# A change to a kernel

A Trainium2 kernel in raw Bass. Each change is traced through the code before it is run; then its result is given, and at the end why.

## The inputs

From the reference program:

~~~python
kernel_name = 'mk_xattn_ffn_d2_seqx_r8_94c3e8'
~~~

The reference program's inputs, by name, type and shape:

~~~text
x: float32 [2, 512, 128]
ctx_1024: float32 [2, 77, 128]
fside_Bx16_0: float32 [2, 16]
L0_xattn_ln1_w: float32 [128]
L0_xattn_ln1_b: float32 [128]
L0_xattn_ln2_w: float32 [128]
L0_xattn_ln2_b: float32 [128]
L0_xattn_Wq: float32 [128, 1024]
L0_xattn_Wkv: float32 [128, 2048]
L0_xattn_Wout: float32 [1024, 128]
L0_ffn_Ws: float32 [128, 8]
L0_ffn_bs: float32 [8]
L0_ffn_W1: float32 [8, 128, 512]
L0_ffn_b1: float32 [8, 512]
L0_ffn_W2: float32 [8, 512, 128]
L0_ffn_b2: float32 [8, 128]
L1_xattn_Wq: float32 [128, 128]
L1_xattn_bq: float32 [128]
L1_xattn_Wk: float32 [128, 128]
L1_xattn_bk: float32 [128]
L1_xattn_Wv: float32 [128, 128]
L1_xattn_bv: float32 [128]
L1_ffn_router_weight: float32 [32, 128]
L1_ffn_router_bias: float32 [32]
L1_ffn_gate_w: float32 [32, 64, 128]
L1_ffn_up_w: float32 [32, 64, 128]
L1_ffn_down_w: float32 [32, 128, 64]
L1_ffn_shared_gate_w: float32 [128, 128]
L1_ffn_shared_up_w: float32 [128, 128]
L1_ffn_shared_down_w: float32 [128, 128]
~~~

## The kernel

This version passes the check below. Parts that the changes do not touch are left out, as marked.

~~~python
from contextlib import ExitStack
import concourse.bass as bass
from concourse import mybir
ALU = mybir.AluOpType
ACT = mybir.ActivationFunctionType
X = mybir.AxisListType.X
F32 = mybir.dt.float32
BF16 = mybir.dt.bfloat16
I32 = mybir.dt.int32
F32R = mybir.dt.float32r
P = 128
B = 2
T = 8
TB = T // B
N = T * P
J = 77
BJ = B * J
H, DH = 16, 64
PAIRS = H // 2
JM, JR = 64, J - 64
RG = 8 * JR
NC = PAIRS + 2
HB = [6, 6, 4]
E0, F0 = 8, 512
FC = F0 // P
# ... lines 26 to 28 left out
E1, I1 = 32, 64
NG, GE = 4, 8
CH = E1 * I1 // P
CHS = CH + 1
LEAD = 6
NHU, NHW = LEAD + 2, 3
EPS = 1e-5
def block_kernel(nc, x, ctx, ctx_t, cols, f_pair, f_head, row, w_kv, wq_t, w_out, w1, w2, b2, l1w, gate, up, down,
                 out):
    es = ExitStack()
    with es:
        def sb(name, shape, dt=F32):
            return es.enter_context(nc.sbuf_tensor(name, shape, dt))
        def sem(name):
            return es.enter_context(nc.semaphore(name))
        ps = es.enter_context(nc.psum_tensor("ps", [P, 8, 512], F32))
        def bank(b, a=0, n=512, p=P):
            return ps[0:p, b, a:a + n]
        def bank16(b):
            return ps[:, b, :].bitcast(BF16)
        xs = sb("xs", [P, T, P])
        z = sb("z", [P, T, P])
        zT = sb("zT", [P, N])
        st = sb("st", [P, T, 6])
# ... lines 53 to 60 stand in the diff
        ones16 = sb("ones16", [P, P], BF16)
        ones_row = sb("ones_row", [1, P])
        tri16 = sb("tri16", [P, P], BF16)
# ... lines 64 to 67 left out
        esel = sb("esel", [3 * E1, CH * P], BF16)
# ... lines 69 to 72 left out
        cl = sb("cl", [P, 6 + E0 * FC])
        fp = sb("fp", [2, 2 * PAIRS])
        fh = sb("fh", [H, B])
        rw = sb("rw", [P, E0 + P + E1])
        bs_b, bv_b, rb_b = rw[:, 0:E0], rw[:, E0:E0 + P], rw[:, E0 + P:E0 + P + E1]
        wk = sb("wk", [P, H * DH])
        wv = sb("wv", [P, H * DH])
        wqT = sb("wqT", [P, PAIRS, P])
# ... lines 81 to 88 stand in the diff
        def part_of(at, size, pattern, dt=F32, **dims):
            return region[:, at:at + size].bitcast(dt).rearrange(pattern, **dims)
        stc = sb("stc", [J, B, 6])
        mvc = sb("mvc", [J, B, 2])
        rstdc = sb("rstdc", [J, B])
        zc = sb("zc", [J, B, P])
        xnT = sb("xnT", [P, BJ])
        scl = sb("scl", [P, PAIRS, B])
# ... lines 97 to 103 stand in the diff
        sm1 = sb("sm1", [P, 2, H])
        rc1 = sb("rc1", [P, 2, H])
        pe_ = part_of(0, 2 * H * J, "p (s h j) -> p s h j", s=2, h=H)
        pn = part_of(2 * H * J, 2 * H * J, "p (s k) -> p s k", s=2)
        pT = part_of(4 * H * J, 2 * NC * P, "p (s c q) -> p s c q", s=2, c=NC)
# ... lines 109 to 124 left out
        S = part_of(0, T * E0 * P // 2, "p (t e s) -> p t e s", BF16, t=T, e=E0)
# ... lines 126 to 152 left out
        wp = sb("wp", [P, TB, 3, E1], BF16)
        wT = sb("wT", [3 * E1, N], BF16)
        W = TB * P
        first = ExitStack()
        with first:
            gs = first.enter_context(nc.sbuf_tensor("gs", [P, CHS * P], F32))
            us = first.enter_context(nc.sbuf_tensor("us", [P, CHS * P], F32))
            M = first.enter_context(nc.sbuf_tensor("M", [P, B, H, J], F32))
# ... lines 161 to 177 stand in the diff
        consts_ready = sem("consts_ready")
        moe_consts_ready = sem("moe_consts_ready")
        dve_step = sem("dve_step")
# ... lines 181 to 183 left out
        ln_stats = sem("ln_stats")
        ln_rstd = sem("ln_rstd")
# ... lines 186 to 192 left out
        kT_ready = sem("kT_ready")
        v_done = sem("v_done")
        vmain_ready = sem("vmain_ready")
        vrem_ready = sem("vrem_ready")
        vzero = sem("vzero")
        wks_ready = sem("wks_ready")
        ks_done = sem("ks_done")
        ks_read = sem("ks_read")
        crp_ready = sem("crp_ready")
        crow_ready = sem("crow_ready")
        zT_done = sem("zT_done")
        zT_ready = sem("zT_ready")
        m_done = sem("m_done")
        m_even = sem("m_even")
        m_odd = sem("m_odd")
        u_done = sem("u_done")
        u_main = sem("u_main")
        u_rem = sem("u_rem")
        s_done = sem("s_done")
        sub_done = sem("sub_done")
# ... lines 213 to 217 left out
        pv_done = sem("pv_done")
        x1_ready = sem("x1_ready")
# ... lines 220 to 241 left out
        h_done = sem("h_done")
        hg_ready = sem("hg_ready")
        y_done = sem("y_done")
# ... lines 245 to 250 stand in the diff
        s1_done = sem("s1_done")
        p1s_ready = sem("p1s_ready")
# ... lines 253 to 273 left out
        block = es.enter_context(nc.Block())
        @block.sync
# ... lines 276 to 298 stand in the diff
                  .then_inc(stored, 16)
            sp.wait_ge(stored, 16 * B)
        @block.gpsimd
        def _(pool):
            steps = [0]
            def link(ins):
                steps[0] += 1
                ins.then_inc(pool_step, 1)
                pool.wait_ge(pool_step, steps[0])
            g = nc.gpsimd
            link(g.memset(ident[:], 0.0))
            link(g.affine_select(out=ident[:], in_=ident[:], compare_op=ALU.not_equal, fill=1.0, base=0,
                                 pattern=[[-1, P]], channel_multiplier=1))
            link(g.memset(pair_sel[:], 1.0))
            link(g.affine_select(out=pair_sel[:], in_=pair_sel[:], compare_op=ALU.is_ge, fill=0.0, base=0,
                                 pattern=[[1, P]], channel_multiplier=-DH))
# ... lines 315 to 338 stand in the diff
            g.iota(slot_no[:], [[1, P]], base=1, channel_multiplier=0, allow_small_or_imprecise_dtypes=True)
            g.iota(digit_i[:], [[1, NM]], base=1, channel_multiplier=0)
            link(g.memset(earlier[:], 1.0))
            g.affine_select(out=earlier[:], in_=earlier[:], compare_op=ALU.is_gt, fill=0.0, base=0,
# ... lines 343 to 356 stand in the diff
                pool.wait_ge(exp_done, 2 * i + 2)
                if i >= 2:
                    pool.wait_ge(t_done, 3 * (i - 1))
                for j0, nj, at in ((0, JM, 0), (JM, JR, H * JM)):
                    ins = g.tensor_tensor(pn[:, s, at:at + H * nj].rearrange("p (h j) -> p h j", h=H),
# ... lines 362 to 368 stand in the diff
                link(g.tensor_copy(zp[:, part], src[:]))
                link(g.tensor_tensor(zr[:], src[:], zp[:, part], ALU.subtract))
            g.tensor_copy(zp[:, 2], zr[:]).then_inc(zp_ready, 1)
            pool.wait_ge(pr_ready, 1)
            for part in range(2):
                src = pr[:] if part == 0 else prr[:, 0]
                link(g.tensor_copy(prp[:, :, :, part], src))
                link(g.tensor_tensor(prr[:, 0], src, prp[:, :, :, part], ALU.subtract))
            g.tensor_copy(prp[:, :, :, 2], prr[:, 0]).then_inc(prp_ready, 1)
            for whole, hi, lo, name in ((gs, gate_hi, gate_lo, "gate"), (us, up_hi, up_lo, "up")):
# ... lines 379 to 387 stand in the diff
                g.tensor_tensor(z_lo[:, r], zT[:, r], z_hi[:, r].bitcast(F32), ALU.subtract).then_inc(zlo_ready, 1)
        @block.scalar
# ... lines 390 to 423 stand in the diff
                a.activation(pe_[:, s, 0:12, :], pe_[:, s, 0:12, :], ACT.Exp).then_inc(exp_done, 1)
                act.wait_ge(sub_done, 2 * i + 2)
                a.activation(pe_[:, s, 12:16, :], pe_[:, s, 12:16, :], ACT.Exp).then_inc(exp_done, 1)
            def evac(i):
                s = i % 2
                if i >= 2:
                    act.wait_ge(pv_done, i - 1)
                for k in range(3):
                    act.wait_ge(t_done, 3 * i + k + 1)
                    if k < 2:
                        a.activation(pT[:, s, 4 * k:4 * k + 4, :], bank(3 + k).rearrange("p (c q) -> p c q", c=4),
                                     ACT.Copy).then_inc(pT_ready, 1)
                    else:
# ... lines 437 to 452 stand in the diff
                act.wait_ge(st_done, t + 1)
                a.activation(ST[:, t].rearrange("p e s -> p (e s)"), bank16(3 + t % 2), ACT.Copy)\
                 .then_inc(ST_ready, 1)
            act.wait_ge(gather_done, 1)
            for half in range(2):
                a.activation(xin[:, 4 * half:4 * half + 4, :], bank(half).rearrange("p (e s) -> p e s", e=4),
                             ACT.Copy).then_inc(xin_ready, 1)
            for e in range(E0):
# ... lines 461 to 463 left out
                for f in range(FC):
                    ins = a.activation(hg[:, e % 2, f, :], bank(5 + e % 2, P * f, P), ACT.Gelu_apprx_tanh,
                                       bias=cl[:, 6 + FC * e + f:7 + FC * e + f])
# ... lines 467 to 472 left out
            for b in range(B):
                act.wait_ge(p1T_done, b + 1)
                a.activation(p1T[:, b], bank(3 + 3 * b, 0, TB * P, J), ACT.Copy).then_inc(p1T_ready, 1)
            for b in range(B):
                zcopy(b, 3)
                a.activation(z_hi[:, 512 * b:512 * b + 512], bank(b), ACT.Copy).then_inc(zhi_ready, 1)
# ... lines 479 to 494 left out
        def _(pe):
            mm = nc.tensor.matmul
            tr = nc.tensor.transpose
            pe.wait_ge(consts_ready, 1)
            pe.wait_ge(ld["fp"], 16)
            mm(bank(7, 0, 16), pair_sel[:], fp[:], start=True, stop=True).then_inc(fexp_done, 1)
# ... lines 501 to 506 left out
            pe.wait_ge(ld["wk"], 16)
            for k in range(3):
                for c in range(3 * k, min(3 * k + 3, PAIRS)):
                    ins = mm(bank(k, BJ * (c - 3 * k), BJ), wk[:, P * c:P * c + P], xnT[:], start=True, stop=True)
# ... lines 511 to 574 stand in the diff
            def turn(i):
                s = i % 2
                pe.wait_ge(nrm_done, i + 1)
                if i == 0:
                    pe.wait_ge(u_main, 4)
                    pe.wait_ge(u_rem, 1)
                else:
                    pe.wait_ge(pT_ready, 3 * i)
                for k in range(3):
                    for c in range(4 * k, min(4 * k + 4, NC)):
                        if c < PAIRS:
                            ins = tr(bank(3 + k, P * (c % 4), P), pn[:, s, P * c:P * c + P], ident[:])
                        else:
                            q = c - PAIRS
                            ins = tr(bank(5, P * q, P, RG), pn[:, s, H * JM + RG * q:H * JM + RG * q + RG], ident[:])
                    ins.then_inc(t_done, 1)
            def attend(i):
                s, b = i % 2, i // TB
                if i >= 2:
                    pe.wait_ge(x1_ready, i - 1)
                for c in range(NC):
                    if c % 4 == 0:
                        pe.wait_ge(pT_ready, 3 * i + c // 4 + 1)
# ... lines 598 to 609 stand in the diff
            for b in range(B):
                ins = mm(bank(4, P * b, P, J), cT[:, J * b:J * b + J], l1vT, start=True, stop=True)
            ins.then_inc(l1v_done, 1)
# ... lines 613 to 620 stand in the diff
            ins.then_inc(lg_done, 1)
            for k in range(SEARCH):
# ... lines 623 to 629 left out
            for k in range(T - 1):
                for w in range(2):
                    mm(rank[:, w, k + 1:T, :], ones16[:],
                       ge[:, w, k, :].unsqueeze(1).broadcast_to([P, T - 1 - k, E0]),
                       start=False, stop=(k == T - 2), skip_group_check=True)
            for t in range(T):
                ins = mm(bank(7, 64, E0), ones16[:], ge[:, 0, t, :], start=(t == 0), stop=(t == T - 1))
# ... lines 637 to 642 stand in the diff
                    for part in range(3):
                        ins = mm(bank(half), zp[:, part, t, :],
                                 S[:, t, 4 * half:4 * half + 4, :].rearrange("p e s -> p (e s)"),
                                 start=(t == 0 and part == 0), stop=(t == T - 1 and part == 2))
# ... lines 647 to 656 left out
            def expert_h(e):
                if e == 0:
                    pe.wait_ge(ld["w1"], 16)
# ... lines 660 to 665 left out
            def expert_y(e):
                if e == 0:
                    pe.wait_ge(ld["w2"], 16)
# ... lines 669 to 698 left out
            for b in range(B):
                pe.wait_ge(zT_ready, 5 + b)
# ... lines 701 to 710 left out
            for b in range(B):
                pe.wait_ge(p1T_ready, b + 1)
                for t in range(TB):
                    ins = mm(bank(5 + 2 * b, P * t, P), p1T[:, b, P * t:P * t + P], v1[:, b, :], start=True, stop=True)
                ins.then_inc(pv1_done, 1)
            for b in range(B):
                trans_half(b, b, 3 * T + 4 * b + 4)
# ... lines 718 to 724 stand in the diff
                for t in range(TB):
                    q = TB * b + t
                    ins = mm(bank(7, E1 * q, E1), zT[:, P * q:P * q + P], rwT, start=True, stop=True)
# ... lines 728 to 761 left out
            def down_mm(n):
                b, c = divmod(n, CHS)
                if c < CH:
                    pe.wait_ge(hw_ready, CH * b + c + 1)
# ... lines 766 to 771 left out
                mm(bank(6), dn[:, P * c:P * c + P], rhs, start=(c == 0), stop=(c == CH)).then_inc(dn_done, 1)
# ... lines 773 to 793 left out
        def _(dve):
            v = nc.vector
            steps = [0]
            def link(ins):
                steps[0] += 1
                ins.then_inc(dve_step, 1)
                dve.wait_ge(dve_step, steps[0])
            def stats(t0, t1):
                for t in range(t0, t1):
                    ins = v.bn_stats(st[:, t, :], xs[:, t, :])
                link(ins)
                for t in range(t0, t1):
                    ins = v.bn_aggr(mv[:, t, :], st[:, t, :])
                return ins
            def norm(t0, t1, r):
                for t in range(t0, t1):
                    v.tensor_scalar(z[:, t, :], xs[:, t, :], mv[:, t, 0:1], r[:, t:t + 1], ALU.subtract, ALU.mult)\
                     .then_inc(z_ready, 1)
            dve.wait_ge(ld["ctx"], 16)
# ... lines 813 to 819 left out
            dve.wait_ge(ctx_stats, 1)
            for b in range(B):
# ... lines 822 to 845 stand in the diff
                c0, c1_ = 3 * k, min(3 * k + 3, PAIRS)
# ... lines 847 to 859 stand in the diff
                    for c in range(2):
                        pp = (2 * k + c) % 4
# ... lines 862 to 877 stand in the diff
                    return ps[:, 0:2, 0:6 * J].rearrange("p k (h j) -> p k h j", j=J)
                return ps[:, 2:3, 0:4 * J].rearrange("p k (h j) -> p k h j", j=J)
            def submax(i):
                s = i % 2
                for g, (a, b) in enumerate(SG):
                    dve.wait_ge(s_done, 2 * i + g + 1)
# ... lines 884 to 888 left out
                    v.tensor_tensor(pe_[:, s, a:b, :].rearrange("p (k h) j -> p k h j", k=k), sbank(g),
                                    mx1[:, s, a:b].rearrange("p (k h) -> p k h", k=k).unsqueeze(3)
                                    .broadcast_to([P, k, h, J]), ALU.subtract).then_inc(sub_done, 1)
# ... lines 892 to 896 left out
            def resid(i):
                dve.wait_ge(pv_done, i + 1)
                v.tensor_tensor(xs[:, i, :], xs[:, i, :], bank(6 + i % 2, 0, P), ALU.add).then_inc(x1_ready, 1)
# ... lines 900 to 917 stand in the diff
            dve.wait_ge(ld["row"], 16)
            v.tensor_tensor(v1[:], bank(4, 0, 2 * P, J).rearrange("p (b d) -> p b d", b=B),
                            bv_b[0:J].unsqueeze(1).broadcast_to([J, B, P]), ALU.add).then_inc(l1v_ready, 1)
# ... lines 921 to 928 stand in the diff
            link(ins)
            link(v.memset(best[:], 0.0))
# ... lines 931 to 935 left out
            v.tensor_tensor(lg[:], lg[:], bt(sm8[:, 0, :]), ALU.subtract).then_inc(lgs_ready, 1)
# ... lines 937 to 939 left out
            v.tensor_tensor(pr[:], lg[:], bt(sm8[:, 2, :]), ALU.mult).then_inc(pr_ready, 1)
# ... lines 941 to 975 left out
            dve.wait_ge(ld["b2"], 16)
            for e in range(E0):
# ... lines 978 to 986 left out
                v.tensor_tensor(yp[:, s, 2], y3[:], yp[:, s, 1], ALU.subtract).then_inc(yp_ready, 1)
            for b in range(B):
                dve.wait_ge(sc_done, 2 * (E0 - 1) + b + 1)
                link(v.tensor_tensor(xs[:, TB * b:TB * b + TB, :], xs[:, TB * b:TB * b + TB, :],
                                     bank(3 + b).rearrange("p (t d) -> p t d", t=TB), ALU.add))
# ... lines 992 to 998 stand in the diff
                dve.wait_ge(s1_done, b + 1)
                s1 = bank(2 + 2 * b, 0, TB * J).rearrange("p (t j) -> p t j", t=TB)
# ... lines 1001 to 1007 left out
            for b in range(B):
                dve.wait_ge(pv1_done, b + 1)
                for t in range(TB):
                    q = TB * b + t
                    ins = v.scalar_tensor_tensor(out=xs[:, q, :], in0=bank(5 + 2 * b, P * t, P),
                                                 scalar=sm4[:, b, 2, t:t + 1], in1=xs[:, q, :], op0=ALU.mult,
                                                 op1=ALU.add)
                ins.then_inc(x3_ready, 1)
# ... lines 1016 to 1022 stand in the diff
                dve.wait_ge(sig_ready, b + 1)
                link(v.tensor_tensor(sf[:], sc[:, b], rb_b.unsqueeze(1).broadcast_to([P, TB, E1]), ALU.add))
# ... lines 1025 to 1065 left out
            def route_weights(b):
# ... lines 1067 to 1078 left out
                v.tensor_tensor(wp[:, :, 2, :], r1[:], wp[:, :, 1, :], ALU.subtract).then_inc(wp_ready, 1)
            def mul_up(n):
# ... lines 1081 to 1084 left out
                v.tensor_tensor(hu[:, n % NHU, :], sg[:, n % 2, :], bank(2 + n % 2), ALU.mult).then_inc(hu_ready, 1)
            def mul_w(n):
# ... lines 1087 to 1094 left out
                v.tensor_tensor(hw[:, m % NHW, :], hu[:, n % NHU, :], bank(4 + m % 2), ALU.mult).then_inc(hw_ready, 1)
            def add_out(b):
                dve.wait_ge(yt_done, b + 1)
                v.tensor_tensor(xs[:, TB * b:TB * b + TB, :], xs[:, TB * b:TB * b + TB, :],
                                bank(7).rearrange("p (t d) -> p t d", t=TB), ALU.add).then_inc(yo_ready, 1)
# ... lines 1100 to 1103 left out
            for n in range(len(ROUTE), B * CHS + LEAD):
                if n >= LEAD:
                    mul_w(n - LEAD)
                    if n - LEAD == CH:
                        dve.wait_ge(dn_done, CHS)
# ... lines 1109 to 1115 left out
            dve.wait_ge(dn_done, B * CHS)
# ... lines 1117 to 1158 left out
~~~

## The check

Each version is built for the chip and then run in the instruction-level simulator with its race detector on. The run must end, and the outputs must be finite and agree with the reference within bounds. A version can fail by a data race, a semaphore race, a deadlock, NaN or inf, wrong values, a read of memory that it has not written, or a refusal by the build. The simulator fills memory that was never written with NaN and refuses most reads of bytes that still belong to an earlier tile.

## Change 1, to the kernel above

~~~diff
--- before.py
+++ after.py
@@ -53,8 +53,6 @@
         mv = sb("mv", [P, T, 2])
         veps = sb("veps", [P, T])
         rstd = sb("rstd", [P, T])
-        rsq = sb("rsq", [P, T])
-        rstd2 = sb("rstd2", [P, T])
         neghalf = sb("neghalf", [P, T])
         ident = sb("ident", [P, P])
         ident16 = sb("ident16", [P, P], BF16)
@@ -81,8 +79,6 @@
         lw = sb("lw", [P, 3 * P + E1 + E0])
         l1q, l1kT, l1vT, rwT = lw[:, 0:P], lw[:, P:2 * P], lw[:, 2 * P:3 * P], lw[:, 3 * P:3 * P + E1]
         rwS = lw[:, 3 * P + E1:3 * P + E1 + E0]
-        w1s = sb("w1s", [P, E0, F0])
-        w2s = sb("w2s", [P, E0, FC, P])
         b2s = sb("b2s", [P, E0, P])
         dn = sb("dn", [P, CHS * P])
         region = sb("region", [P, 2 * T * E0 * P // 2])
@@ -97,7 +93,7 @@
         wks = sb("wks", [P, H])
         cr = sb("cr", [H, 3, B, J])
         crp = sb("crp", [H, 3, B, J], BF16)
-        crow = sb("crow", [3, B, H, J], BF16)
+        crow = sb("crow", [3, H, B, J], BF16)
         vmain = part_of(0, PAIRS * B * P, "p (c b k) -> p c b k", c=PAIRS, b=B)
         vrem = part_of(PAIRS * B * P, 2 * B * 5 * RG, "p (q b k) -> p q b k", q=2, b=B)
         mx1 = sb("mx1", [P, 2, H])
@@ -161,17 +157,23 @@
             U = first.enter_context(nc.sbuf_tensor("U", [P, B, NC, P], F32))
             kT = first.enter_context(nc.sbuf_tensor("kT", [P, PAIRS, B, J], F32))
             wo = first.enter_context(nc.sbuf_tensor("wo", [P, PAIRS, P], F32))
+            M_hi = first.enter_context(nc.sbuf_tensor("M_hi", [P, B, H, J], F32R))
+            M_lo = first.enter_context(nc.sbuf_tensor("M_lo", [P, B, H, J], F32R))
+            zq_hi = first.enter_context(nc.sbuf_tensor("zq_hi", [P, N], F32R))
+            zq_lo = first.enter_context(nc.sbuf_tensor("zq_lo", [P, N], F32R))
         gate_lo = sb("gate_lo", [P, CHS * P], F32R)
         up_lo = sb("up_lo", [P, CHS * P], F32R)
         gate_hi = sb("gate_hi", [P, CHS * P], F32R)
         up_hi = sb("up_hi", [P, CHS * P], F32R)
         z_hi = sb("z_hi", [P, N], F32R)
         z_lo = sb("z_lo", [P, N], F32R)
-        spare = sb("spare", [P, B * H * J + B * NC * P + BJ * PAIRS + PAIRS * P - 2 * CHS * P - 2 * N])
+        w1s = sb("w1s", [P, E0, F0])
+        w2s = sb("w2s", [P, E0, FC, P])
         hu = part_of(0, NHU * W, "p (s q) -> p s q", s=NHU)
         hw = part_of(NHU * W, NHW * W, "p (s q) -> p s q", s=NHW)
         sg = part_of((NHU + NHW) * W, 2 * W, "p (s q) -> p s q", s=2)
         yT = region[:, (NHU + NHW + 2) * W:(NHU + NHW + 3) * W]
+        UB = [7, 3, 4, 6]
         ld = {k: sem("ld_" + k) for k in ("x", "ctx", "ctx_t", "cols", "fp", "fh", "row", "wk", "wv", "wq", "wo",
                                           "l1w", "w1", "w2", "b2", "gate", "up", "down")}
         pool_step = sem("pool_step")
@@ -245,6 +247,12 @@
         yp_ready = sem("yp_ready")
         sc_done = sem("sc_done")
         gate_split = sem("gate_split")
+        mhi_ready = sem("mhi_ready")
+        mlo_ready = sem("mlo_ready")
+        zqhi_ready = sem("zqhi_ready")
+        zqlo_ready = sem("zqlo_ready")
+        ident16_ready = sem("ident16_ready")
+        esel_ready = sem("esel_ready")
         zhi_ready = sem("zhi_ready")
         zlo_ready = sem("zlo_ready")
         x2_ready = sem("x2_ready")
@@ -276,23 +284,24 @@
         def _(sp):
             sp.dma_start(c_nat[:], ctx.rearrange("b j d -> j b d")).then_inc(ld["ctx"], 16)
             sp.dma_start(cl[:], cols).then_inc(ld["cols"], 16)
-            sp.dma_start(fp[:], f_pair).then_inc(ld["fp"], 16)
-            sp.dma_start(xs[:], x).then_inc(ld["x"], 16)
             sp.dma_start(wqT[:], wq_t.rearrange("(c p) d -> p c d", p=P)).then_inc(ld["wq"], 16)
+            sp.dma_start(wv[:], w_kv[:, H * DH:2 * H * DH]).then_inc(ld["wv"], 16)
             sp.dma_start(fh[:], f_head).then_inc(ld["fh"], 16)
+            sp.dma_start(wo[:], w_out.rearrange("(c p) d -> p c d", p=P)).then_inc(ld["wo"], 16)
+            sp.dma_start(rw[:], row.broadcast_to([P, E0 + P + E1])).then_inc(ld["row"], 16)
+            sp.wait_ge(crp_ready, 1)
+            for part in range(3):
+                sp.dma_start(crow[part:part + 1, :, :, :], crp[:, part, :, :]).then_inc(crow_ready, 16)
             sp.dma_start(cT[:], ctx_t).then_inc(ld["ctx_t"], 16)
             sp.dma_start(lw[:], l1w).then_inc(ld["l1w"], 16)
-            sp.wait_ge(crp_ready, 1)
-            for part in range(3):
-                for b in range(B):
-                    sp.dma_start(crow[part:part + 1, b, :, :], crp[:, part, b, :]).then_inc(crow_ready, 16)
-            sp.dma_start(rw[:], row.broadcast_to([P, E0 + P + E1])).then_inc(ld["row"], 16)
-            sp.dma_start(w1s[:], w1.rearrange("p (e f) -> p e f", e=E0)).then_inc(ld["w1"], 16)
-            sp.dma_start(w2s[:], w2.rearrange("p (e c d) -> p e c d", e=E0, c=FC)).then_inc(ld["w2"], 16)
             sp.dma_start(b2s[:].rearrange("p e d -> p (e d)"), b2.broadcast_to([P, E0 * P])).then_inc(ld["b2"], 16)
             sp.dma_start(gs[:], gate).then_inc(ld["gate"], 16)
             sp.dma_start(us[:], up).then_inc(ld["up"], 16)
             sp.dma_start(dn[:], down).then_inc(ld["down"], 16)
+            sp.wait_ge(s_done, 2 * T)
+            sp.wait_ge(pv_done, T)
+            sp.dma_start(w1s[:], w1.rearrange("p (e f) -> p e f", e=E0)).then_inc(ld["w1"], 16)
+            sp.dma_start(w2s[:], w2.rearrange("p (e c d) -> p e c d", e=E0, c=FC)).then_inc(ld["w2"], 16)
             for b in range(B):
                 sp.wait_ge(yo_ready, b + 1)
                 sp.dma_start(out[b].rearrange("(t p) d -> p t d", p=P), xs[:, TB * b:TB * b + TB, :])\
@@ -315,24 +324,25 @@
             link(g.affine_select(out=pair_sel[:], in_=pair_sel[:], compare_op=ALU.is_ge, fill=0.0, base=DH - 1,
                                  pattern=[[-1, P]], channel_multiplier=DH))
             link(g.memset(neghalf[:], -0.5))
-            g.tensor_copy(ident16[:], ident[:])
             g.memset(ones_row[:], 1.0)
             g.memset(ones16[:], 1.0).then_inc(consts_ready, 1)
             pool.wait_ge(ctx_stats, 1)
             link(g.tensor_scalar(rstdc[:], mvc[:, :, 1], EPS, None, ALU.add))
             g.tensor_tensor(rstdc[:], rstdc[:], neghalf[0:J, 0:B], ALU.pow).then_inc(ctx_rstd, 1)
             g.memset(vmain, 0.0)
+            g.memset(vrem, 0.0).then_inc(vzero, 1)
             def ln(a, b, count):
                 pool.wait_ge(ln_stats, count)
                 link(g.tensor_scalar(veps[:, a:b], mv[:, a:b, 1], EPS, None, ALU.add))
                 return g.tensor_tensor(rstd[:, a:b], veps[:, a:b], neghalf[:, a:b], ALU.pow)
-            link(ln(0, T, 1))
-            link(g.tensor_tensor(rsq[:], rstd[:], rstd[:], ALU.mult))
-            link(g.tensor_tensor(rsq[:], rsq[:], mv[:, :, 1], ALU.mult))
-            link(g.tensor_scalar(rsq[:], rsq[:], EPS, None, ALU.add))
-            link(g.tensor_tensor(rstd2[:], rsq[:], neghalf[:], ALU.pow))
-            g.tensor_tensor(rstd[:], rstd[:], rstd2[:], ALU.mult).then_inc(ln_rstd, 1)
-            g.memset(vrem, 0.0).then_inc(vzero, 1)
+            pool.wait_ge(ln_stats, 1)
+            link(g.tensor_scalar(veps[:], mv[:, :, 1], 1.0 + EPS, EPS * EPS, ALU.mult, ALU.add))
+            g.tensor_tensor(rstd[:], veps[:], neghalf[:], ALU.pow).then_inc(ln_rstd, 1)
+            pool.wait_ge(ks_read, 1)
+            for part in range(2):
+                link(g.tensor_copy(crp[:, part], cr[:, part]))
+                link(g.tensor_tensor(cr[:, part + 1], cr[:, part], crp[:, part], ALU.subtract))
+            g.tensor_copy(crp[:, 2], cr[:, 2]).then_inc(crp_ready, 1)
             link(g.memset(tri16[:], 1.0))
             g.affine_select(out=tri16[:], in_=tri16[:], compare_op=ALU.is_ge, fill=0.0, base=0,
                             pattern=[[1, P]], channel_multiplier=-1)
@@ -343,14 +353,15 @@
                             pattern=[[1, NG], [-1, NG]], channel_multiplier=0)
             link(g.memset(scan_keep[:], 1.0))
             link(g.memset(scan_keep[:, :, 0:1], 0.0))
-            link(g.memset(esel[:], 1.0))
-            for part in range(3):
-                e = esel[part * E1:(part + 1) * E1, :]
-                link(g.affine_select(out=e, in_=e, compare_op=ALU.is_ge, fill=0.0, base=0,
-                                     pattern=[[1, CH * P]], channel_multiplier=-I1))
-                link(g.affine_select(out=e, in_=e, compare_op=ALU.is_ge, fill=0.0, base=I1 - 1,
-                                     pattern=[[-1, CH * P]], channel_multiplier=I1))
-            g.memset(veps[:], 0.0).then_inc(moe_consts_ready, 1)
+            g.memset(esel[0:1, 0:1], 1.0).then_inc(moe_consts_ready, 1)
+            pool.wait_ge(pool_step, steps[0])
+            def low_parts(b):
+                pool.wait_ge(mhi_ready, b + 1)
+                g.tensor_tensor(M_lo[:, b], M[:, b], M_hi[:, b].bitcast(F32), ALU.subtract).then_inc(mlo_ready, 1)
+                pool.wait_ge(zqhi_ready, b + 1)
+                r = slice(512 * b, 512 * b + 512)
+                g.tensor_tensor(zq_lo[:, r], zT[:, r], zq_hi[:, r].bitcast(F32), ALU.subtract).then_inc(zqlo_ready, 1)
+            low_parts(0)
             for i in range(T):
                 s = i % 2
                 pool.wait_ge(rc_ready, i + 1)
@@ -362,7 +373,11 @@
                                           pe_[:, s, :, j0:j0 + nj],
                                           rc1[:, s].unsqueeze(2).broadcast_to([P, H, nj]), ALU.mult)
                 ins.then_inc(nrm_done, 1)
-            ln(0, T, 2).then_inc(ln_rstd, 1)
+                if i == 1:
+                    low_parts(1)
+                if i == T - 2:
+                    ln(0, TB, 2).then_inc(ln_rstd, 1)
+            ln(TB, T, 3).then_inc(ln_rstd, 1)
             pool.wait_ge(z_ready, 2 * T)
             for part in range(2):
                 src = z if part == 0 else zr
@@ -379,9 +394,17 @@
                 pool.wait_ge(ld[name], 16)
                 link(g.tensor_copy(hi[:], whole[:]))
                 g.tensor_tensor(lo[:], whole[:], hi[:].bitcast(F32), ALU.subtract).then_inc(gate_split, 1)
+            link(g.memset(esel[:], 1.0))
+            for part in range(3):
+                e = esel[part * E1:(part + 1) * E1, :]
+                link(g.affine_select(out=e, in_=e, compare_op=ALU.is_ge, fill=0.0, base=0,
+                                     pattern=[[1, CH * P]], channel_multiplier=-I1))
+                ins = g.affine_select(out=e, in_=e, compare_op=ALU.is_ge, fill=0.0, base=I1 - 1,
+                                      pattern=[[-1, CH * P]], channel_multiplier=I1)
+            ins.then_inc(esel_ready, 1)
             for k in range(2):
                 for b in range(B):
-                    ln(TB * b, TB * b + TB, 3 + 2 * k + b).then_inc(ln_rstd, 1)
+                    ln(TB * b, TB * b + TB, 4 + 2 * k + b).then_inc(ln_rstd, 1)
             for b in range(B):
                 pool.wait_ge(zhi_ready, b + 1)
                 r = slice(512 * b, 512 * b + 512)
@@ -390,34 +413,44 @@
         def _(act):
             a = nc.scalar
             act.dma_start(wk[:], w_kv[:, 0:H * DH]).then_inc(ld["wk"], 16)
-            act.dma_start(wv[:], w_kv[:, H * DH:2 * H * DH]).then_inc(ld["wv"], 16)
-            act.dma_start(wo[:], w_out.rearrange("(c p) d -> p c d", p=P)).then_inc(ld["wo"], 16)
+            act.dma_start(xs[:], x).then_inc(ld["x"], 16)
+            act.dma_start(fp[:], f_pair).then_inc(ld["fp"], 16)
+            act.wait_ge(consts_ready, 1)
+            a.activation(ident16[:], ident[:], ACT.Copy).then_inc(ident16_ready, 1)
+            for k in range(3):
+                act.wait_ge(m_done, 2 * k + 1)
+                nh = min(3, 8 - 3 * k)
+                for b in range(B):
+                    src = bank(3 + k, 0, nh * BJ).rearrange("p (h b j) -> p h b j", h=nh, b=B)
+                    ins = a.activation(M[:, b, 6 * k:6 * k + 2 * nh:2, :], src[:, :, b, :], ACT.Copy)
+                ins.then_inc(m_even, 1)
+            act.wait_ge(ld["cols"], 16)
+            for half in range(2):
+                act.wait_ge(zT_done, half + 1)
+                a.activation(zT[:, 512 * half:512 * half + 512], bank(7 if half == 0 else 2), ACT.Identity,
+                             bias=cl[:, 3:4], scale=cl[:, 2:3]).then_inc(zT_ready, 1)
+            def high_parts(b):
+                if b == 0:
+                    act.wait_ge(m_even, 3)
+                    act.wait_ge(m_odd, 3)
+                    act.wait_ge(zT_ready, 2)
+                a.activation(M_hi[:, b], M[:, b], ACT.Copy).then_inc(mhi_ready, 1)
+                a.activation(zq_hi[:, 512 * b:512 * b + 512], zT[:, 512 * b:512 * b + 512], ACT.Copy)\
+                 .then_inc(zqhi_ready, 1)
+            high_parts(0)
             act.wait_ge(vzero, 1)
             for k in range(4):
-                act.wait_ge(v_done, k + 1)
+                act.wait_ge(vrem_ready, k + 1)
                 for h2 in range(2):
                     r = slice(DH * h2, DH * h2 + DH)
                     src = ps[r, 3 + k, 0:2 * BJ].rearrange("p (c b j) -> p c b j", c=2, b=B)
                     ins = a.activation(vmain[r, 2 * k:2 * k + 2, :, JM * h2:JM * h2 + JM], src[:, :, :, 0:JM], ACT.Copy)
                 ins.then_inc(vmain_ready, 1)
-            act.wait_ge(ld["cols"], 16)
-            for half in range(2):
-                act.wait_ge(zT_done, half + 1)
-                a.activation(zT[:, 512 * half:512 * half + 512], bank(7), ACT.Identity, bias=cl[:, 3:4],
-                             scale=cl[:, 2:3]).then_inc(zT_ready, 1)
-            for k in range(3):
-                act.wait_ge(m_done, 2 * k + 1)
-                nh = min(3, 8 - 3 * k)
-                for b in range(B):
-                    src = bank(k, 0, nh * BJ).rearrange("p (h b j) -> p h b j", h=nh, b=B)
-                    ins = a.activation(M[:, b, 6 * k:6 * k + 2 * nh:2, :], src[:, :, b, :], ACT.Copy)
-                ins.then_inc(m_even, 1)
-            for b in range(B):
-                for half in range(2):
-                    act.wait_ge(u_done, 2 * b + half + 1)
-                    a.activation(U[:, b, 4 * half:4 * half + 4, :],
-                                 bank([6, 7, 3, 4][2 * b + half]).rearrange("p (c d) -> p c d", c=4), ACT.Copy)\
-                     .then_inc(u_main, 1)
+            def u_copy(k):
+                b, half = divmod(k, 2)
+                act.wait_ge(u_done, k + 1)
+                a.activation(U[:, b, 4 * half:4 * half + 4, :],
+                             bank(UB[k]).rearrange("p (c d) -> p c d", c=4), ACT.Copy).then_inc(u_main, 1)
             def exps(i):
                 s = i % 2
                 act.wait_ge(sub_done, 2 * i + 1)
@@ -437,16 +470,22 @@
                         a.activation(pT[0:RG, s, 8:10, :],
                                      bank(5, 0, 256, RG).rearrange("p (c q) -> p c q", c=2),
                                      ACT.Copy).then_inc(pT_ready, 1)
-            for i in range(T + 2):
-                if i >= 2:
-                    evac(i - 2)
-                if i < T:
-                    exps(i)
             def zcopy(half, k):
                 act.wait_ge(zT_done, 2 * k + half + 1)
                 a.activation(zT[:, 512 * half:512 * half + 512], bank(half), ACT.Copy).then_inc(zT_ready, 1)
-            for half in range(2):
-                zcopy(half, 1)
+            u_copy(0)
+            exps(0)
+            for k in range(1, 4):
+                u_copy(k)
+            exps(1)
+            high_parts(1)
+            for i in range(2, T + 2):
+                if i == T + 1:
+                    zcopy(0, 1)
+                evac(i - 2)
+                if i < T:
+                    exps(i)
+            zcopy(1, 1)
             act.wait_ge(lgs_ready, 1)
             a.activation(lg[:], lg[:], ACT.Exp).then_inc(lge_ready, 1)
             for t in range(T):
@@ -511,64 +550,74 @@
                 ins.then_inc(k_done, 1)
             pe.wait_ge(wks_ready, 1)
             mm(bank(7, 0, BJ, H), wks[:], xnT[:], start=True, stop=True).then_inc(ks_done, 1)
-            pe.wait_ge(ld["wv"], 16)
-            for k in range(4):
-                for c in range(2 * k, 2 * k + 2):
-                    ins = mm(bank(3 + k, BJ * (c - 2 * k), BJ), wv[:, P * c:P * c + P], xnT[:], start=True, stop=True)
-                ins.then_inc(v_done, 1)
             def trans_half(half, b, count):
                 pe.wait_ge(z_ready, count)
                 for t in range(4):
                     ins = tr(bank(b, P * t, P), z[:, 4 * half + t, :], ident[:])
                 ins.then_inc(zT_done, 1)
-            pe.wait_ge(ks_read, 1)
-            trans_half(0, 7, 4)
-            pe.wait_ge(zT_ready, 1)
-            trans_half(1, 7, 8)
-            pe.wait_ge(kT_ready, 3)
             pe.wait_ge(ld["wq"], 16)
             for k in range(3):
+                pe.wait_ge(kT_ready, k + 1)
                 for h2 in range(2):
-                    if h2 == 1:
-                        pe.wait_ge(vmain_ready, k + 1)
-                        pe.wait_ge(vrem_ready, k + 1)
                     r = slice(DH * h2, DH * h2 + DH)
                     for c in range(3 * k, min(3 * k + 3, PAIRS)):
-                        ins = mm(bank(3 * h2 + k, BJ * (c - 3 * k), BJ), wqT[r, c, :],
+                        ins = mm(bank(3 + k if h2 == 0 else [6, 0, 1][k], BJ * (c - 3 * k), BJ), wqT[r, c, :],
                                  kT[r, c].rearrange("p b j -> p (b j)"), start=True, stop=True)
                     ins.then_inc(m_done, 1)
-            pe.wait_ge(ld["wo"], 16)
-            pe.wait_ge(vmain_ready, 4)
-            pe.wait_ge(vrem_ready, 4)
-            pe.wait_ge(zT_ready, 2)
-            for b in range(B):
-                for half in range(2):
-                    if b == 1:
-                        pe.wait_ge(m_odd, half + 1)
+                if k == 1:
+                    pe.wait_ge(ks_read, 1)
+                    trans_half(0, 7, 4)
+            trans_half(1, 2, 8)
+            pe.wait_ge(ld["wv"], 16)
+            for k in range(4):
+                if k < 3:
+                    pe.wait_ge(m_even, k + 1)
+                else:
+                    pe.wait_ge(m_odd, 1)
+                for c in range(2 * k, 2 * k + 2):
+                    ins = mm(bank(3 + k, BJ * (c - 2 * k), BJ), wv[:, P * c:P * c + P], xnT[:], start=True, stop=True)
+                ins.then_inc(v_done, 1)
+            def u_mains():
+                pe.wait_ge(ld["wo"], 16)
+                pe.wait_ge(vmain_ready, 4)
+                pe.wait_ge(vrem_ready, 4)
+                for k in range(4):
+                    b, half = divmod(k, 2)
                     for c in range(4):
                         p = 4 * half + c
-                        ins = mm(bank([6, 7, 3, 4][2 * b + half], P * c, P), vmain[:, p, b, :], wo[:, p, :],
-                                 start=True, stop=True)
+                        ins = mm(bank(UB[k], P * c, P), vmain[:, p, b, :], wo[:, p, :], start=True, stop=True)
                     ins.then_inc(u_done, 1)
-            pe.wait_ge(m_odd, 3)
-            for b in range(B):
-                for q in range(2):
-                    for c in range(4):
-                        ins = mm(bank(5, P * (2 * b + q), P, RG), vrem[:, q, b, RG * c:RG * c + RG], wo[:, 4 * q + c, :],
-                                 start=(c == 0), stop=(c == 3))
-            ins.then_inc(u_done, 1)
-            pe.wait_ge(m_even, 3)
-            pe.wait_ge(crow_ready, 16 * 6)
+            def u_rems():
+                for b in range(B):
+                    for q in range(2):
+                        for c in range(4):
+                            ins = mm(bank(5, P * (2 * b + q), P, RG), vrem[:, q, b, RG * c:RG * c + RG],
+                                     wo[:, 4 * q + c, :], start=(c == 0), stop=(c == 3))
+                ins.then_inc(u_done, 1)
             def scores(i):
                 b = i // TB
-                if i > 0:
-                    pe.wait_ge(sub_done, 2 * i)
+                if i == 0:
+                    pe.wait_ge(m_even, 3)
+                    pe.wait_ge(m_odd, 3)
+                    pe.wait_ge(zT_ready, 2)
+                    pe.wait_ge(crow_ready, 16 * 3)
+                if i == 2 or i == TB:
+                    pe.wait_ge(mlo_ready, b + 1)
+                    pe.wait_ge(zqlo_ready, b + 1)
                 h0 = 0
                 for k, nh in enumerate(HB):
-                    mm(bank(k, 0, nh * J), zT[:, P * i:P * i + P], M[:, b, h0:h0 + nh, :].rearrange("p h j -> p (h j)"),
-                       start=True, stop=False)
-                    ins = mm(bank(k, 0, nh * J), ones16[0:3, :],
-                             crow[:, b, h0:h0 + nh, :].rearrange("p h j -> p (h j)"), start=False, stop=True)
+                    if i > 0 and k != 1:
+                        pe.wait_ge(sub_done, 2 * i - 1 if k == 0 else 2 * i)
+                    cols = lambda m: m[:, b, h0:h0 + nh, :].rearrange("p h j -> p (h j)")
+                    r = slice(P * i, P * i + P)
+                    if i < 2:
+                        mm(bank(k, 0, nh * J), zT[:, r], cols(M), start=True, stop=False)
+                    else:
+                        mm(bank(k, 0, nh * J), zq_hi[:, r], cols(M_hi), start=True, stop=False)
+                        mm(bank(k, 0, nh * J), zq_hi[:, r], cols(M_lo), start=False, stop=False)
+                        mm(bank(k, 0, nh * J), zq_lo[:, r], cols(M_hi), start=False, stop=False)
+                    ins = mm(bank(k, 0, nh * J).rearrange("p (h j) -> p h j", h=nh), ones16[0:3, :],
+                             crow[:, h0:h0 + nh, b, :], start=False, stop=True)
                     if k >= 1:
                         ins.then_inc(s_done, 1)
                     h0 += nh
@@ -598,12 +647,18 @@
                     r = P if c < PAIRS else RG
                     ins = mm(bank(6 + s, 0, P), pT[0:r, s, c, :], U[0:r, b, c, :], start=(c == 0), stop=(c == NC - 1))
                 ins.then_inc(pv_done, 1)
-            for i in range(T + 2):
+            scores(0)
+            u_mains()
+            scores(1)
+            u_rems()
+            for i in range(2, T + 2):
                 if i < T:
                     scores(i)
-                if i >= 2:
-                    turn(i - 2)
-                    attend(i - 2)
+                if i == T + 1:
+                    pe.wait_ge(sub_done, 2 * T)
+                    trans_half(0, 0, T + 4)
+                turn(i - 2)
+                attend(i - 2)
             pe.wait_ge(ld["l1w"], 16)
             pe.wait_ge(ld["ctx_t"], 16)
             mm(bank(3, 0, BJ), l1kT, cT[:], start=True, stop=True).then_inc(l1k_done, 1)
@@ -613,8 +668,7 @@
             pe.wait_ge(l1k_ready, 1)
             mm(bank(5, 0, BJ), l1q, k1T[:], start=True, stop=True)
             mm(bank(5, 256, BJ, 1), cl[:, 4:5], k1T[:], start=True, stop=True).then_inc(l1m_done, 1)
-            for half in range(2):
-                trans_half(half, half, T + 4 * half + 4)
+            trans_half(1, 1, T + 8)
             pe.wait_ge(zT_ready, 4)
             for t in range(T):
                 ins = mm(bank(2, E0 * t, E0), zT[:, P * t:P * t + P], rwS, start=True, stop=True)
@@ -637,6 +691,7 @@
             ins.then_inc(rank_done, 1)
             pe.wait_ge(zp_ready, 1)
             pe.wait_ge(prp_ready, 1)
+            pe.wait_ge(ident16_ready, 1)
             for t in range(T):
                 pe.wait_ge(S_ready, t + 1)
                 for half in range(2):
@@ -718,7 +773,7 @@
             pe.wait_ge(zT_ready, 8)
             pe.wait_ge(gate_split, 2)
             pe.wait_ge(ld["down"], 16)
-            pe.wait_ge(moe_consts_ready, 1)
+            pe.wait_ge(esel_ready, 1)
             for b in range(B):
                 if b == 1:
                     pe.wait_ge(sig_ready, 1)
@@ -822,24 +877,16 @@
                 ins = v.tensor_scalar(zc[:, b, :], c_nat[:, b, :], mvc[:, b, 0:1], rstdc[:, b:b + 1], ALU.subtract,
                                       ALU.mult)
             ins.then_inc(zc_ready, 1)
+            dve.wait_ge(ld["x"], 16)
+            stats(0, T).then_inc(ln_stats, 1)
             dve.wait_ge(fexp_done, 1)
             v.tensor_scalar(scl[:], bank(7, 0, 16).rearrange("p (c b) -> p c b", b=B), 1.0, DH ** -0.5, ALU.add,
                             ALU.mult).then_inc(scl_ready, 1)
             dve.wait_ge(ld["cols"], 16)
             dve.wait_ge(zcT_done, 1)
             v.tensor_scalar(xnT[:], bank(7, 64, BJ), cl[:, 0:1], cl[:, 1:2], ALU.mult, ALU.add).then_inc(xnT_ready, 1)
-            dve.wait_ge(ld["x"], 16)
-            stats(0, T).then_inc(ln_stats, 1)
             dve.wait_ge(ld["wk"], 16)
             v.tensor_reduce(wks[:], wk[:].rearrange("p (h d) -> p h d", h=H), X, ALU.add).then_inc(wks_ready, 1)
-            dve.wait_ge(ks_done, 1)
-            dve.wait_ge(ld["fh"], 16)
-            for b in range(B):
-                ins = v.tensor_scalar(cr[:, 0, b, :], bank(7, J * b, J, H), fh[:, b:b + 1], DH ** -0.5, ALU.mult,
-                                      ALU.mult)
-            ins.then_inc(ks_read, 1)
-            dve.wait_ge(ln_rstd, 1)
-            norm(0, T, rstd)
             dve.wait_ge(scl_ready, 1)
             for k in range(3):
                 dve.wait_ge(k_done, k + 1)
@@ -847,13 +894,26 @@
                 v.tensor_tensor(kT[:, c0:c1_], bank(k, 0, BJ * (c1_ - c0)).rearrange("p (c b j) -> p c b j", b=B, j=J),
                                 scl[:, c0:c1_, :].unsqueeze(3).broadcast_to([P, c1_ - c0, B, J]), ALU.mult)\
                  .then_inc(kT_ready, 1)
-            dve.wait_ge(ks_read, 1)
-            for part in range(2):
-                link(v.tensor_copy(crp[:, part], cr[:, part]))
-                link(v.tensor_tensor(cr[:, part + 1], cr[:, part], crp[:, part], ALU.subtract))
-            v.tensor_copy(crp[:, 2], cr[:, 2]).then_inc(crp_ready, 1)
+                if k == 1:
+                    dve.wait_ge(ln_rstd, 1)
+                    norm(0, TB, rstd)
+            dve.wait_ge(ks_done, 1)
+            dve.wait_ge(ld["fh"], 16)
+            for b in range(B):
+                ins = v.tensor_scalar(cr[:, 0, b, :], bank(7, J * b, J, H), fh[:, b:b + 1], DH ** -0.5, ALU.mult,
+                                      ALU.mult)
+            ins.then_inc(ks_read, 1)
+            norm(TB, T, rstd)
+            for k in range(3):
+                dve.wait_ge(m_done, 2 * k + 2)
+                nh = min(3, 8 - 3 * k)
+                for b in range(B):
+                    src = bank([6, 0, 1][k], 0, nh * BJ).rearrange("p (h b j) -> p h b j", h=nh, b=B)
+                    ins = v.tensor_copy(M[:, b, 6 * k + 1:6 * k + 2 * nh:2, :], src[:, :, b, :])
+                ins.then_inc(m_odd, 1)
+            dve.wait_ge(vzero, 1)
             for k in range(4):
-                dve.wait_ge(vmain_ready, k + 1)
+                dve.wait_ge(v_done, k + 1)
                 for h2 in range(2):
                     r = slice(DH * h2, DH * h2 + DH)
                     src = ps[r, 3 + k, 0:2 * BJ].rearrange("p (c b j) -> p c b j", c=2, b=B)
@@ -862,16 +922,6 @@
                         at = RG * pp + 2 * JR * pp + JR * h2
                         ins = v.tensor_copy(vrem[r, k // 2, :, at:at + JR], src[:, c, :, JM:J])
                 ins.then_inc(vrem_ready, 1)
-            for k in range(3):
-                dve.wait_ge(m_done, 2 * k + 2)
-                nh = min(3, 8 - 3 * k)
-                for b in range(B):
-                    src = bank(3 + k, 0, nh * BJ).rearrange("p (h b j) -> p h b j", h=nh, b=B)
-                    ins = v.tensor_copy(M[:, b, 6 * k + 1:6 * k + 2 * nh:2, :], src[:, :, b, :])
-                ins.then_inc(m_odd, 1)
-            dve.wait_ge(u_done, 5)
-            v.tensor_copy(U[0:RG, :, 8:10, :], bank(5, 0, 512, RG).rearrange("p (b q d) -> p b q d", b=B, q=2))\
-             .then_inc(u_rem, 1)
             SG = [(0, 12), (12, 16)]
             def sbank(g):
                 if g == 0:
@@ -900,18 +950,31 @@
                 if i > 0:
                     dve.wait_ge(x1_ready, i)
                     v.bn_stats(st[:, i - 1, :], xs[:, i - 1, :])
+            def aggregate(t0, t1):
+                for t in range(t0, t1):
+                    ins = v.bn_aggr(mv[:, t, :], st[:, t, :])
+                ins.then_inc(ln_stats, 1)
             for i in range(T + 3):
                 if 1 <= i <= T:
                     sums(i - 1)
                 if i < T:
                     submax(i)
+                if i == 1:
+                    dve.wait_ge(u_done, 5)
+                    v.tensor_copy(U[0:RG, :, 8:10, :], bank(5, 0, 512, RG).rearrange("p (b q d) -> p b q d", b=B, q=2))\
+                     .then_inc(u_rem, 1)
                 if i >= 3:
                     resid(i - 3)
+                if i == TB + 3:
+                    dve.wait_ge(x1_ready, TB + 1)
+                    aggregate(0, TB)
+                if i == T:
+                    dve.wait_ge(ln_rstd, 2)
+                    dve.wait_ge(ln_stats, 2)
+                    norm(0, TB, rstd)
             dve.wait_ge(x1_ready, T)
             link(v.bn_stats(st[:, T - 1, :], xs[:, T - 1, :]))
-            for t in range(T):
-                ins = v.bn_aggr(mv[:, t, :], st[:, t, :])
-            ins.then_inc(ln_stats, 1)
+            aggregate(TB, T)
             dve.wait_ge(l1k_done, 1)
             v.tensor_scalar(k1T[:], bank(3, 0, BJ), cl[:, 5:6], None, ALU.add).then_inc(l1k_ready, 1)
             dve.wait_ge(l1v_done, 1)
@@ -921,8 +984,8 @@
             dve.wait_ge(l1m_done, 1)
             v.tensor_copy(c1[:], bank(5, 256, BJ, 1))
             v.tensor_copy(M1[:], bank(5, 0, BJ)).then_inc(l1m_ready, 1)
-            dve.wait_ge(ln_rstd, 2)
-            norm(0, T, rstd)
+            dve.wait_ge(ln_rstd, 3)
+            norm(TB, T, rstd)
             dve.wait_ge(moe_consts_ready, 1)
             for k in range(SEARCH):
                 ins = v.tensor_scalar(digits[:, k, :], digit_i[:], 3 * (SEARCH - 1 - k), None, ALU.logical_shift_left)
@@ -992,7 +1055,7 @@
                 stats(TB * b, TB * b + TB).then_inc(ln_stats, 1)
             v.memset(sm4[:], 0.0).then_inc(x2_ready, 1)
             for b in range(B):
-                dve.wait_ge(ln_rstd, 3 + b)
+                dve.wait_ge(ln_rstd, 4 + b)
                 norm(TB * b, TB * b + TB, rstd)
             dve.wait_ge(x2_ready, 1)
             for b in range(B):
@@ -1016,7 +1079,7 @@
                 dve.wait_ge(x3_ready, b + 1)
                 stats(TB * b, TB * b + TB).then_inc(ln_stats, 1)
             for b in range(B):
-                dve.wait_ge(ln_rstd, 5 + b)
+                dve.wait_ge(ln_rstd, 6 + b)
                 norm(TB * b, TB * b + TB, rstd)
             by_group = sf[:].rearrange("p t (g k) -> p (t g) k", g=NG)
             def route_groups(b):
~~~

### Trace

1. Hunks in order.
   - `rsq`, `rstd2` go. `w1s`, `w2s` move behind `first`; `spare` goes. `crow` becomes `[3, H, B, J]`. `M_hi`, `M_lo`, `zq_hi`, `zq_lo` join `first`. `UB = [7, 3, 4, 6]` is new, with six new semaphores.
   - SP: load order changes, three `crow` DMAs, `w1s`/`w2s` after `s_done` 2T and `pv_done` T.
   - Pool: one-step `rstd`, earlier `vrem` memset, `crp` splitting, `low_parts`, late `esel`, shifted `ln` counts.
   - ACT: `ident16`, even `M` copies from banks 3 to 5, `zT` from banks 7 and 2, `high_parts`, `vmain` after `vrem_ready`, `u_copy` interleaved with `exps`.
   - PE: `M` before V, `u_mains`/`u_rems` placed between `scores(0)` and `scores(1)` and after, float32r scores from i = 2, early `trans_half(0, 0, T + 4)`.
   - DVE: reordering, odd `M` from banks 6, 0, 1, `u_rem` copy moved into i == 1, `aggregate`, split `norm`.

2. Space and overlay. In words, `first` holds 4352 + 2464 + 2560 + 1232 + 1024 = 11632, plus 4928 + 2048, so 18608. Behind it come 8704 + 2048 + 4096 + 4096 = 18944. The passing layout had 11632 here plus 8192 for the weights elsewhere, 19824, so usage falls. `w1s` lies at 10752..14848 over the tail of `wo`, `M_hi` and part of `M_lo`; `w2s` lies over the rest of `M_lo` and both `zq` tiles. Could the weight DMA overwrite live operands? All scores reads precede `s_done` 16, and PE took `mlo_ready` and `zqlo_ready` before them, so Pool's reads of `M_hi` and `zq_hi` are also behind. Closed.

3. `rstd`. The old product is ((var+eps)(var/(var+eps)+eps))^-0.5 = (var(1+eps)+eps²)^-0.5, and the new line computes exactly `1.0 + EPS`, `EPS * EPS`. Equal.

4. `crow`. Each DMA moves 16·2·77 = 2464 elements in order h, b, j on both sides. Three increments of 16 meet `16 * 3`. The moving operand `crow[:, h0:h0 + nh, b, :]` is [3, nh, 77], and the output is viewed [P, nh, 77]. Consistent.

5. Could SP's `crp_ready` wait hang the start? It needs `ks_read`, hence `wk`, `fh`, `cols`, `ctx`, `fp` and `x`, all issued on SP before it or on ACT. `cT` and `lw` serve only the later attention. No cycle.

6. PSUM up to `scores(0)`. Even `M` uses banks 3, 4, 5; odd uses 6, 0, 1. Bank 0 at k = 1 follows `kT_ready` 2; bank 1 at k = 2 follows `kT_ready` 3. V in banks 3, 4, 5 follows `m_even` 1, 2, 3, and bank 6 follows `m_odd` 1. `trans_half(1, 2, 8)` follows `kT_ready` 3. `scores(0)` needs `m_odd` 3 and `zT_ready` 2, freeing banks 0, 1, 2. The Trainium skill requires two engines to be kept apart by bank and quadrant; these waits do so. `vrem_ready` before the ACT `vmain` copy separates the two readers of banks 3 to 6.

7. Region layout, since the U matmuls now come later. `vmain = part_of(0, PAIRS * B * P, ...)` is words 0..2048. `vrem` starts at 2048 with 2·2·5·104 = 2080 words, ending at 4128. `pe_ = part_of(0, 2 * H * J, ...)` is words 0..2464: slot 0 is 0..1232, slot 1 is 1232..2464. `pn` slot 0 is 2464..3696. So `pe_` slot 0 shares bytes with `vmain` pairs c = 0..4 (256 words each), and `pn` slot 0 shares bytes with `vrem`.

8. Who holds `vmain` when `pe_` is first written? PE now runs `scores(0)`, then `u_mains()`. `scores(0)` waits for `m_even` 3, `m_odd` 3, `zT_ready` 2, `crow_ready` 48. None of these is an ACT `vmain` completion. Its k = 1 matmul raises `s_done` to 1. Only afterwards does `u_mains` wait `vmain_ready` 4 and read `vmain[:, p, b, :]` for p = 0..7.

9. DVE's side. After `vrem_ready` 4, the old `dve.wait_ge(u_done, 5)` is removed from before the loop. At i = 0 it runs `submax(0)`: `dve.wait_ge(s_done, 1)`, then `v.tensor_tensor(pe_[:, s, a:b, :], ...)` for heads 0..12, words 0..924. These are `vmain` pairs 0 to 3. The U wait now stands at i == 1, after `submax(1)`.

10. Does anything order that write after the reads? `s_done` 1 comes before every `u_mains` matmul in PE order, so it cannot cover them. The new `u_done` wait comes two submaxes later. Lines 884 to 888 of `submax` are left out; they are unchanged, and no printed line supplies the edge. On DVE's printed path to this write there is no `u_done` wait and no `vmain_ready` wait.

11. The ACT writer is exposed as well. `vmain` copy k = 3 starts after `vrem_ready` 4, while DVE continues to `submax(0)`; it writes pairs 6 and 7, outside slot 0. Copies k = 0 and 1 write pairs 0..3 and follow `vrem_ready` 1 and 2 with no printed completion edge to DVE. ACT also runs `exps(0)` after only `u_copy(0)`, i.e. `u_done` 1, rewriting slot 0 while U matmuls for b = 1 still read pairs 0..3.

12. A second instance of the same pattern. At i = 1 `sums(0)` and `submax(1)` precede the `u_done` 5 wait. `submax(1)` writes words 1232..2464 after `s_done` 3, raised in `scores(1)`, ahead of `u_rems`. The part from 2048 belongs to `vrem`, which `u_rems` reads. Pool's first `pn` write, after `rc_ready` 1, needs no U completion either.

13. Remaining places. `sub_done` 2i − 1 frees banks 0 and 1, and 2i frees bank 2. The `ln_stats` sequence 1, 2, 3, then 4 to 7 agrees with `ln` and `ln_rstd`. `esel` is complete before `esel_ready`, and PE waits for it. These hold.

14. Weighing. The overlay in steps 7 to 10 is met at the first `submax`. DVE's write of `pe_` slot 0 and PE's reads of `vmain` share bytes with no printed ordering, on every schedule. Corrupted U and wrong values could follow, but the race detector should report the unordered pair first. The forecast is a data race in `region`.

Verdict before the run: it fails with a data race (chance of passing: 5 in 100).

### Result

The version failed with a data race.

~~~text
RaceCondition: Single-core race (core 0)
WRITE(region) without proper synchronization with prior op READ(region) which is PE instruction #51, but this WRITE is only synchronized with PE instructions through #48.
Prior Instruction I-653 :  PE Matmult wait:S[vrem_ready]>=4 out=[dt.float32@ps_set+3584:[[4096, 128], [1, 128]]] in=[dt.float32@wo_set:[[1024, 128], [1, 128]], dt.float32@region_set:[[8192, 128], [1, 128]]] start_tensor_calc=True stop_tensor_calc=True tile_size=(128, 128) tile_position=(0, 0) 
Current Instruction I-2241 : DVE TensorTensor wait:S[dve_step]>=3 out=[dt.float32@region_set:[[8192, 128], [1, 924]]] in=[dt.float32@ps_set:[[4096, 128], [512, 2], [1, 462]], dt.float32@mx1_set:[[32, 128], [1, 12], [0, 77]]] op=AluOpType.subtract  update:S[sub_done]++1
~~~

## Trying a fix

Steps 8 to 10 found it: I-653, PE #51, reads `vmain` pair 0 for bank 7 (+3584); I-2241 writes 924 words there, covered only through #48. `submax(0)` needs `u_done` 4; `sums(0)`, before Pool's `pn`, needs 5 (step 12). `aggregate(0, TB)` likewise lacks completion of `bn_stats` 3.

~~~diff
--- before.py
+++ after.py
@@ -950,18 +950,19 @@
                 if i > 0:
                     dve.wait_ge(x1_ready, i)
-                    v.bn_stats(st[:, i - 1, :], xs[:, i - 1, :])
+                    link(v.bn_stats(st[:, i - 1, :], xs[:, i - 1, :]))
             def aggregate(t0, t1):
                 for t in range(t0, t1):
                     ins = v.bn_aggr(mv[:, t, :], st[:, t, :])
                 ins.then_inc(ln_stats, 1)
+            dve.wait_ge(u_done, 4)
             for i in range(T + 3):
+                if i == 1:
+                    dve.wait_ge(u_done, 5)
+                    v.tensor_copy(U[0:RG, :, 8:10, :], bank(5, 0, 512, RG).rearrange("p (b q d) -> p b q d", b=B, q=2))\
+                     .then_inc(u_rem, 1)
                 if 1 <= i <= T:
                     sums(i - 1)
                 if i < T:
                     submax(i)
-                if i == 1:
-                    dve.wait_ge(u_done, 5)
-                    v.tensor_copy(U[0:RG, :, 8:10, :], bank(5, 0, 512, RG).rearrange("p (b q d) -> p b q d", b=B, q=2))\
-                     .then_inc(u_rem, 1)
                 if i >= 3:
                     resid(i - 3)
~~~

`u_done` 4 covers all `vmain` reads, and 5 covers the `vrem` reads before `submax(1)` and Pool's `pn`. No cycle arises: `u_mains` needs no `sub_done`, and `scores(1)` ahead of `u_rems` needs only `submax(0)`. The link also completes `bn_stats` 3, which was issued after the increment that `x1_ready` 5 counts. The risk is a later fault hidden in the float32r scores, the early norm or left-out lines; the printed counts agree, so a pass is likely. Chance of passing: 85 in 100.

The patched version failed with a data race.

~~~text
RaceCondition: Serialization hazard (Pool instruction with Q7 core 0 reading SBUF partitions 64-79 then Pool instruction with Q7 core 4 reading SBUF partitions 64-79): the earlier instruction is Pool instruction #78 and engine Pool is only synchronized with Pool instructions through #77 when the current instruction issues; two Q7 cores both reading, or both writing, the same 16 SBUF partitions at the same time can corrupt data and hang the Pool engine (seen on trn2 hardware). Make the Pool engine wait for the earlier instruction's completion before it issues the current one.
Earlier instruction:
[cut]
~~~

### A second try, on top of the first

The `region` race no longer shows; another fault that it hid does. Pool #78 reads partitions 64-79 with Q7 core 0, so its operand starts at partition 64; the message is cut before naming it. The only printed match is `esel[part * E1:(part + 1) * E1, :]` at `part` 2. Change 1 left that slice's second `affine_select` outside `link` and put `ln` next, whose operands start at partition 0, giving 64-79 to core 4. `ln` waits only for `ln_stats` 4, which counts nothing from this selection, so Pool is covered only through #77. A repair can supply Pool's wait for that selection's completion. `esel_ready` already signals it, so waiting there suffices. Within the `esel` loop, cores 0 and 1 take new partitions for each part; no second printed slip appears.

~~~diff
--- before.py
+++ after.py
@@ -403,4 +403,5 @@
                                       pattern=[[-1, CH * P]], channel_multiplier=I1)
             ins.then_inc(esel_ready, 1)
+            pool.wait_ge(esel_ready, 1)
             for k in range(2):
                 for b in range(B):
~~~

The new wait completes the partition-64 selection before the first later `ln` instruction issues. Its only increment comes from an instruction issued before it, so it cannot form a cycle; PE waits for the same count of 1, and nothing resets it. The run had already passed the attention loop. What remains is a fault later in the routing or expert part, where the printed `ln_stats` and `ln_rstd` counts agree. A pass is likely. Chance of passing: 88 in 100.

The patched version passed the check.

The run confirms that the printed waits clear the check; the version was not run on a chip. The patch cures both faults. It gives up the overlap of `submax(0)` with the main U matmuls, and of `sums(0)` and `submax(1)` with `u_rems()`. The `link` in `resid` orders every tile where the early `aggregate` needs only tile 3, and no run tested it alone, so it is not proven.

## Why change 1 failed

The rule that decides the first fault comes from the message: a write must be ordered behind the earlier read of its bytes. Before the change, PE issued the U matmuls ahead of the scores, and DVE passed `dve.wait_ge(u_done, 5)` before its submax loop. Both kept `region` safe.

The second rule comes from the second run's message: two Q7 cores must not read, or write, the same 16 SBUF partitions at the same time. Pool therefore needs a wait for the earlier instruction's completion, or an explicit drain, where a different start partition gives the same partitions to another core and both instructions read, or both write, them. Before the change, the last `esel` selection stood inside `link`.

A chip can meet both faults: the Trainium skill's architecture overview calls unsynced concurrent access to one memory a real hazard. The message says of the Q7 case that it can corrupt data and hang the Pool engine, as seen on trn2 hardware.

The trace in hindsight. The forecast was right for change 1. Steps 7 to 10 decided it.

Step 12, "writes words 1232..2464 after `s_done` 3": false. `s_done` 3 releases heads 0..12, words 1232..2156; words 2156..2464 wait for `s_done` 4.

Step 12, Pool's `pn` write "needs no U completion": false. `exp_done` 2 follows `u_copy(0)`, so `u_done` 1 is behind it; 5 is not.

Step 5, "`cT` and `lw` serve only the later attention": false for `lw`. It also holds `rwS` and `rwT`, which the two routers' logits matmuls read. The conclusion of no cycle is not affected.

The faults of steps 11 and 12 are absent from the patched version: `u_done` 4 precedes `submax(0)` and so `exps(0)`, and `u_done` 5 precedes `sums(0)`. That `sums(0)` raises the `rc_ready` 1 for which Pool's `pn` write waits rests on left-out lines.

Step 13 checked `esel` only against PE. It missed that nothing made Pool wait for the last selection before the next `ln`, which the second run reported. It also omits that `x1_ready` TB + 1 comes from the `resid` add, before `bn_stats` of `st[:, 3]`, so it does not order `aggregate(0, TB)`. No run tested that point alone.

To carry over. When a change moves matmuls behind the scores and moves a consumer's wait with them, list the tiles cut from the same buffer. For each first writer, check that a wait behind the last read still precedes it. When it moves Pool instructions on shifted partitions, check that Pool waits for the last one before an instruction that gives those partitions to another core.
